# A change to a kernel

A Trainium2 kernel in raw Bass. Each change is traced through the code before it is run; then its result is given, and at the end why.

## The inputs

The reference program's inputs, by name, type and shape:

~~~text
x: float32 [4, 1024, 256]
cond_1024: float32 [4, 256]
ctx_1024: float32 [4, 64, 256]
L0_xcond_w_ada: float32 [256, 2304]
L0_xcond_b_ada: float32 [2304]
L0_xcond_w_qkv: float32 [256, 768]
L0_xcond_b_qkv: float32 [768]
L0_xcond_w_so: float32 [256, 256]
L0_xcond_b_so: float32 [256]
L0_xcond_w_q: float32 [256, 256]
L0_xcond_b_q: float32 [256]
L0_xcond_w_kv: float32 [256, 512]
L0_xcond_b_kv: float32 [512]
L0_xcond_w_co: float32 [256, 256]
L0_xcond_b_co: float32 [256]
L0_xcond_w_m1: float32 [256, 2048]
L0_xcond_b_m1: float32 [2048]
L0_xcond_w_m2: float32 [1024, 256]
L0_xcond_b_m2: float32 [256]
L1_xcond_Wq: float32 [256, 256]
L1_xcond_bq: float32 [256]
L1_xcond_Wkv: float32 [256, 512]
L1_xcond_bkv: float32 [512]
L1_xcond_Wp: float32 [256, 256]
L1_xcond_bp: float32 [256]
L1_xcond_Wss_q: float32 [256, 512]
L1_xcond_bss_q: float32 [512]
L1_xcond_Wss_kv: float32 [256, 512]
L1_xcond_bss_kv: float32 [512]
~~~

## The kernel

This version passes the check below. Parts that the changes do not touch are left out, as marked.

~~~python
from contextlib import ExitStack
import concourse.bass as bass
from concourse import mybir
F32 = mybir.dt.float32
F32R = mybir.dt.float32r
BF16 = mybir.dt.bfloat16
ALU = mybir.AluOpType
ACT = mybir.ActivationFunctionType
AX_X = mybir.AxisListType.X
P = 128
B, L, C = 4, 1024, 256
LC = 64
H, D = 16, 16
SHIFT = 64
HID = 1024
TOPK = 16
KC = C // P
HPC = P // D
PAIRS = H // 2
RG = 4
RP = P // RG
W = 4
BT = W * P
BLKS = L // BT
J = HID // P
SCORE_SCALE = 1.0 / D ** 0.5
REPLACED = -3.0e38
# ... lines 28 to 32 left out
for _name, _n in (("shift", NMOD * KC), ("scale", NMOD * KC), ("qk", 2 * KC), ("q2", KC), ("k0", KC),
# ... lines 34 to 43 left out
def bank_order():
# ... lines 45 to 49 left out
            yield (*key, k)
    def window(n, w):
        yield ("mT", n, w)
# ... lines 53 to 59 stand in the diff
            yield ("y", layer, n, u)
    def scores(n, halves=(0, 1)):
        for u in halves:
            yield from by_row_group("S", n, u)
# ... lines 64 to 211 left out
class Chain:
    def __init__(self, eng, sem):
        self.eng, self.sem, self.n = eng, sem, 0
    def step(self, instruction):
        self.n += 1
        instruction.then_inc(self.sem, 1)
    def wait(self):
        self.eng.wait_ge(self.sem, self.n)
def build(nc, t_in, out):
    ctx = ExitStack()
    with ctx:
        def sb(name, shape, dt=F32):
            return ctx.enter_context(nc.sbuf_tensor(name, shape, dt))
        def sem(name):
            return ctx.enter_context(nc.semaphore(name))
# ... lines 227 to 251 left out
        pair_mask = sb("pair_mask", [P, 2 * D])
# ... lines 253 to 264 left out
        vpad = sb("vpad", [P, W, PAIRS, 4 * D])
        arena = sb("arena", [P, 12288])
        oT = sb("oT", [P, KC, BT])
# ... lines 268 to 274 left out
        mTs = sb("mTs", [P, BT], F32R)
        mTs3 = sb("mTs3", [P, BT], F32R)
        rden = sb("rden", [P, 2, BT])
# ... lines 278 to 290 stand in the diff
        q2T = q3T = qk[:, KC:, :]
        sa = rden
        w_q3, w_p = w_last[:, 0], w_last[:, 1]
# ... lines 294 to 297 left out
        def divided(layer, n):
            return oT_self if (layer, n) == (4, BLOCKS - 2) else oT
# ... lines 300 to 303 left out
        def cols(ap, at, k, n):
            return ap[:, at:at + k * n].rearrange("p (k n) -> p k n", k=k)
        m2_flat = w_m2[:].rearrange("p j n -> p (j n)")
        ada_first = cols(m2_flat, 0, KC, 3 * C)
        keysT = cols(m2_flat, KC * 3 * C, KC, B * LC)
        ada_rest = cols(arena, 4096, KC, 6 * C)
# ... lines 310 to 316 stand in the diff
        ctx_rows = rden[:, 1, :].rearrange("p (t n) -> p t n", t=B // 2)
        gate_in, row_in = (negm3[:].rearrange("p t r n -> p (t r n)")[:, i * C:(i + 1) * C] for i in range(2))
        gate_out = top[:].rearrange("p h n -> p (h n)")
# ... lines 320 to 358 left out
        s_xh = [sem(f"tiles_normalised{n}") for n in range(5)]
        s_xb = [sem(f"bias{n}_added") for n in range(5)]
        s_rd1 = sem("self_denominators")
# ... lines 362 to 367 stand in the diff
        s_mv_last, s_rstd_last = sem("last_half_moments_done"), sem("last_half_rstd_done")
        s_dve, s_pool, s_act = sem("vector_step"), sem("gpsimd_step"), sem("scalar_step")
        def ps(key):
            return bank[PLACE[key][0]][:]
        def fill_wait(pe, key):
            b, n = PLACE[key]
            if n:
                pe.wait_ge(drained[b], n)
        def filled_wait(eng, key):
            b, n = PLACE[key]
            eng.wait_ge(filled[b], n + 1)
# ... lines 379 to 381 left out
        def fill(ins, key):
            ins.then_inc(filled[PLACE[key][0]], 1)
        def drain(ins, key):
            ins.then_inc(drained[PLACE[key][0]], 1)
# ... lines 386 to 388 left out
        def _(sp):
# ... lines 390 to 489 left out
            for a in range(2, BLOCKS):
                c, b, batch = a - 1, a - 2, a // BLKS
                if a % BLKS == 0:
                    filled_wait(sp, ("y", 1, a - 1, 1))
# ... lines 494 to 497 left out
                if a % BLKS == 0:
                    sp.wait_ge(s_gated[2], batch)
                    load_gate(0, batch)
                    filled_wait(sp, ("S", c, 1, RG - 1))
# ... lines 502 to 506 left out
                else:
                    filled_wait(sp, ("y", 2, b, 1))
                    load(w_co[:], wv("w_co"), s_w[1])
                    load_values(0, batch)
                    filled_wait(sp, ("y", 3, b, 1))
# ... lines 512 to 529 left out
        def _(pool):
            own = Chain(pool, s_pool)
            def layer_rstd(layer, n, tiles=W):
# ... lines 533 to 535 left out
                own.wait()
                nc.gpsimd.tensor_tensor(rstd[:, layer, 0:tiles], veps[:, layer, 0:tiles], minus_half[:, 0:tiles],
                                        ALU.pow).then_inc(s_rstd[layer], 1)
            def half_rstd(layer, u, done):
                pool.wait_ge(s_mv[layer] if u else s_mv_last, BLOCKS if u else 1)
                tiles = slice(2 * u, 2 * u + 2)
                own.step(nc.gpsimd.tensor_scalar(veps[:, layer, tiles], mv[:, layer, tiles, 1], EPS1, 0.0, ALU.add, ALU.add))
                own.wait()
                nc.gpsimd.tensor_tensor(rstd[:, layer, tiles], veps[:, layer, tiles], minus_half[:, 0:2], ALU.pow).then_inc(done, 1)
            def add_bias(layer, n):
# ... lines 546 to 550 left out
                nc.gpsimd.tensor_tensor(dst, dst, row.unsqueeze(1).to_broadcast([P, W, C]), ALU.add).then_inc(s_xb[layer], 1)
            def gate_weight(layer, batch):
                w, chunks = ((w_so, KC), (w_co, KC), (w_m2, J))[layer]
                pool.wait_ge(s_grow[layer], 32 * (batch + 1))
                pool.wait_ge(s_w[layer], 16 * (batch + 1))
                for k in range(0, chunks, KC):
                    i = nc.gpsimd.tensor_tensor(w[:, k:k + KC, :], w[:, k:k + KC, :],
                                                gate[:].unsqueeze(1).to_broadcast([P, KC, C]), ALU.mult)
# ... lines 559 to 568 stand in the diff
            layer_rstd(1, 0)
            layer_rstd(0, 0, B // 2)
            add_bias(1, 0)
            gate_weight(0, 0)
            layer_rstd(2, 0)
            layer_rstd(1, 1)
# ... lines 575 to 589 stand in the diff
                layer_rstd(3, b)
                add_bias(3, b)
# ... lines 592 to 619 stand in the diff
                half_rstd(4, u, s_rstd[4] if u else s_rstd_last)
            add_bias(4, c)
        @block.scalar
        def _(act):
            own = Chain(act, s_act)
            def exp_tables():
                nc.scalar.preload_act_table_set("natural_log_exp_and_others")
            def modulated(layer, n):
                table = {1: cur_front, 2: cur_middle, 4: cur_back}[layer][:, :, MOD_OF[layer]]
                for k in range(KC):
                    key = ("T", layer, n, k)
                    filled_wait(act, key)
                    drain(nc.scalar.activation(hT[:, k, :], ps(key), ACT.Identity,
                                               bias=table[:, 0, k:k + 1], scale=table[:, 1, k:k + 1]), key)
            def modulated_and_rounded(n):
                act.wait_ge(s_cur_back, 16 * (n // BLKS + 1))
                table = cur_back[:, :, MLP]
                for k in range(KC):
                    key = ("T", 3, n, k)
                    filled_wait(act, key)
                    nc.scalar.activation(qr[:, k, :], ps(key), ACT.Identity,
                                         bias=table[:, 0, k:k + 1], scale=table[:, 1, k:k + 1]).then_inc(s_qr, 1)
                for k in range(KC):
                    key = ("T", 3, n, k)
                    drain(nc.scalar.activation(h3T[:, k, :], ps(key), ACT.Identity,
                                               bias=table[:, 0, k:k + 1], scale=table[:, 1, k:k + 1]), key)
            def biased(dst, key, n):
                filled_wait(act, key)
                drain(nc.scalar.activation(dst, ps(key), ACT.Identity, bias=chan[:, n:n + 1]), key)
# ... lines 649 to 651 left out
            def project_qk(n):
                for k in range(KC):
                    key = ("qk", n, k)
                    filled_wait(act, key)
# ... lines 656 to 658 left out
                    drain(i, key)
                for k in range(KC):
                    biased(kT[:, k, :], ("qk", n, KC + k), CB["qk"] + KC + k)
            def self_denominator(n, w):
                key = ("PV", n, w)
                filled_wait(act, key)
# ... lines 665 to 667 left out
                own.step(nc.scalar.activation(r, ps(key)[:, KC * P:], ACT.Ln))
                own.wait()
                nc.scalar.activation(r, r, ACT.Exp, scale=-1.0).then_inc(s_rd1, 1)
            def window(n, w):
                key = ("mT", n, w)
                filled_wait(act, key)
                drain(nc.scalar.activation(mTs[:, w * P:(w + 1) * P], ps(key)[:, 0:P], ACT.Copy), key)
                for r in range(RG):
                    key = ("B", n, w, r)
                    filled_wait(act, key)
                    drain(nc.scalar.activation(pT_self[:, w % 2, 4 * r:4 * r + 4, :], ps(key).rearrange("p (h q) -> p h q", h=4),
                                               ACT.Exp, scale=SCORE_SCALE), key)
            def query(n):
                for k in range(KC):
                    biased(q2T[:, k, :], ("q2", n, k), CB["q2"] + k)
            def last_query(n):
# ... lines 684 to 691 stand in the diff
                        key = ("S", n, u, r)
                        filled_wait(act, key)
                        drain(nc.scalar.activation(S_rows[:, 2 * u:2 * u + 2, :, r, :],
                                                   ps(key).rearrange("p (t c n) -> p t c n", t=2, c=KC), ACT.Copy), key)
            def take_probs(n, tiles=range(W)):
                pT = probs_of(2, n)
                for t in tiles:
                    for k in range(KC):
                        key = ("TP", n, t, k)
# ... lines 701 to 706 stand in the diff
                    key = ("D", layer, n, k)
                    filled_wait(act, key)
                    drain(nc.scalar.activation(r[:, k, :], ps(key), ACT.Ln), key)
                    drained_wait(act, key)
                    nc.scalar.activation(r[:, k, :], r[:, k, :], ACT.Exp, scale=-1.0).then_inc(s_rd[layer], 1)
            def silu(n, j):
# ... lines 713 to 715 left out
                filled_wait(act, key)
                drain(nc.scalar.activation(sa[:, j % 2, :], ps(key), ACT.Silu, bias=chan[:, CB["m1"] + j:CB["m1"] + j + 1]), key)
            def last_exps(n):
                pT = probs_of(4, n)
                key = ("mT3", n)
                filled_wait(act, key)
                drain(nc.scalar.activation(mTs3[:], ps(key), ACT.Copy), key)
                for k in range(KC):
                    for r in range(RG):
                        key = ("B3", n, k, r)
                        filled_wait(act, key)
                        drain(nc.scalar.activation(pT[:, RG * k + r, :], ps(key), ACT.Exp, scale=SCORE_SCALE), key)
            def early_keys_in(a):
                for k in range(KC):
                    key = ("kT", a, k)
                    filled_wait(act, key)
# ... lines 732 to 735 left out
                    drain(i, key)
            def first():
# ... lines 738 to 747 left out
                filled_wait(act, ("mod1",))
                drain(nc.scalar.activation(mod_rows, ps(("mod1",)), ACT.Copy), ("mod1",))
# ... lines 750 to 755 left out
                for k in range(KC):
                    key = ("Tc", k)
                    filled_wait(act, key)
                    for batch in range(B):
                        r = slice(batch * LC, (batch + 1) * LC)
                        i = nc.scalar.activation(srcT[1][:, k, r], ps(key)[:, r], ACT.Identity,
                                                 bias=mod[:, batch, 0, XKV, k:k + 1], scale=mod[:, batch, 1, XKV, k:k + 1])
                    drain(i, key)
# ... lines 764 to 766 left out
            def second():
                act.wait_ge(s_cur_middle, 16)
                act.wait_ge(s_keys_stored, 32)
                modulated(2, 0)
# ... lines 771 to 774 left out
                topk_exp(0, 0)
                act.wait_ge(s_m1_in, 16)
                for k in range(KC):
                    nc.scalar.activation(w_m1[:, k, :], m1_in[:, k, :], ACT.Copy).then_inc(s_m1_round, 1)
                window(1, 0)
                window(1, 1)
                topk_exp(0, 1)
# ... lines 782 to 796 stand in the diff
                front_in(a)
                take_scores(c)
                project_qk(a)
                modulated_and_rounded(b)
# ... lines 801 to 807 stand in the diff
                topk_exp(c, 2)
                window(a, 0)
                window(a, 1)
                self_denominator(a, 0)
# ... lines 812 to 823 stand in the diff
                filled_wait(act, key)
                table = cur_back[:, :, XQ]
                for k in range(KC):
                    i = nc.scalar.activation(hT[:, k, tokens], ps(key)[:, 2 * k * P:2 * (k + 1) * P], ACT.Identity,
                                             bias=table[:, 0, k:k + 1], scale=table[:, 1, k:k + 1])
                drain(i, key)
            def last_half_query(u):
                key, tokens = ("qV", u), slice(2 * u * P, 2 * (u + 1) * P)
                filled_wait(act, key)
# ... lines 833 to 836 left out
                drain(i, key)
            def last_half_exps(n, u):
                tokens = slice(2 * u * P, 2 * (u + 1) * P)
                pT = probs_of(4, n).rearrange("p (k r) q -> p r k q", r=RG)
                key = ("mV", u)
                filled_wait(act, key)
                drain(nc.scalar.activation(mTs3[:, tokens], ps(key)[:, 0:2 * P], ACT.Copy), key)
                for r in range(RG):
                    key = ("BV", u, r)
                    filled_wait(act, key)
                    drain(nc.scalar.activation(pT[:, r, :, tokens], ps(key).rearrange("p (k q) -> p k q", k=KC),
                                               ACT.Exp, scale=SCORE_SCALE), key)
            def last_half_denominator(n, u):
                key = ("DV", u)
                r = reciprocals(4, n)[:, :, 2 * u * P:2 * (u + 1) * P]
                filled_wait(act, key)
                drain(nc.scalar.activation(r, ps(key).rearrange("p (k q) -> p k q", k=KC), ACT.Ln), key)
                drained_wait(act, key)
                nc.scalar.activation(r, r, ACT.Exp, scale=-1.0).then_inc(s_rd[4], 1)
            def last():
# ... lines 857 to 882 stand in the diff
                for j in range(J):
                    silu(c, j)
# ... lines 885 to 899 left out
        def _(dve):
            own = Chain(dve, s_dve)
# ... lines 902 to 905 left out
            def moments_done(layer, tiles):
                own.wait()
# ... lines 908 to 910 left out
            def normalise_tiles(layer, dst, src, tiles):
                for t in range(tiles):
                    nc.vector.tensor_scalar(dst[:, t, :], src[:, t, :], mv[:, layer, t, 0:1], rstd[:, layer, t:t + 1],
                                            ALU.subtract, ALU.mult).then_inc(s_xh[layer], 1)
            def normalise(layer, n, reader=None):
                dve.wait_ge(s_rstd[layer], n + 1)
                if reader:
                    filled_wait(dve, ("T", *reader, KC - 1))
# ... lines 919 to 923 left out
            def residual(layer, n, u):
# ... lines 925 to 930 left out
                filled_wait(dve, key)
                tiles = slice(2 * u, 2 * u + 2)
                src = xin[:, tiles] if layer == 1 else x[:, slot, tiles]
                drain(nc.vector.tensor_tensor(x[:, slot, tiles], ps(key).rearrange("p (t n) -> p t n", t=2), src, ALU.add), key)
# ... lines 935 to 941 left out
            def take_values(n, u):
                key = ("v", n, u)
                filled_wait(dve, key)
                for i in range(2):
                    dst = vpad[:, 2 * u + i].rearrange("p h (s n) -> p h s n", n=D)[:, :, 0:4:3, :]
                    ins = nc.vector.tensor_tensor(
                        dst, ps(key)[:, i * C:(i + 1) * C].rearrange("p (h s n) -> p h s n", s=2, n=D),
                        rows[:, 0, :].rearrange("p (h s n) -> p h s n", s=2, n=D), ALU.add)
                drain(ins, key)
            def window_max(n, w):
                for r in range(RG):
                    key = ("A", n, w, r)
                    filled_wait(dve, key)
                    drain(nc.vector.tensor_reduce(negm[:, w, r, 0:4], ps(key).rearrange("p (h n) -> p h n", h=4),
                                                  AX_X, ALU.max, negate=True), key)
            def window_divide(n, w):
                key = ("PV", n, w)
                dve.wait_ge(s_rd1, n * W + w + 1)
                drain(nc.vector.tensor_tensor(oT_self[:, :, w * P:(w + 1) * P], ps(key)[:, 0:KC * P].rearrange("p (c n) -> p c n", c=KC),
                                              rden_self[:, w % 2, :].rearrange("p (c n) -> p c n", c=KC), ALU.mult), key)
            def cross_divide(layer, n, chunks=range(KC)):
                r, dst = reciprocals(layer, n), divided(layer, n)
                for k in chunks:
                    key = ("O", layer, n, k)
                    filled_wait(dve, key)
# ... lines 967 to 983 stand in the diff
                        scores = Sh[:, h, :] if s < 2 else left[:, h, :]
                        if s % 2 == 0:
                            i = nc.vector.max(eight, scores)
                        else:
# ... lines 988 to 993 stand in the diff
                for k in range(KC):
                    drained_wait(dve, ("T", 3, n, k))
                    nc.vector.tensor_tensor(h_low[:, k, :], h3T[:, k, :], qr[:, k, :], ALU.subtract).then_inc(s_h_low, 1)
            def gated_linear(n, j):
                drained_wait(dve, ("ua", n, j))
                key = ("ub", n, j)
                filled_wait(dve, key)
                at = CB["m1"] + J + j
                drain(nc.vector.scalar_tensor_tensor(hid[:, j, :], ps(key), chan[:, at:at + 1], sa[:, j % 2, :],
                                                     ALU.add, ALU.mult), key)
            def last_max(n, halves=(0, 1)):
                for u in halves:
                    for r in range(RG):
                        key = ("A3", n, u, r)
                        filled_wait(dve, key)
                        drain(nc.vector.tensor_reduce(negm3[:, 2 * u:2 * u + 2, r, 0:4],
                                                      ps(key).rearrange("p (t h n) -> p t h n", t=2, h=4),
                                                      AX_X, ALU.max, negate=True), key)
# ... lines 1012 to 1021 left out
            def early_values(a, u):
                key = ("vc", a, u)
                filled_wait(dve, key)
# ... lines 1025 to 1027 left out
                drain(nc.vector.tensor_tensor(v, ps(key).rearrange("p (b n) -> p b n", b=2),
# ... lines 1029 to 1031 left out
                nc.vector.tensor_tensor(v, v, pair_mask[:].unsqueeze(1).to_broadcast([P, 2 * PAIRS, 2 * D]),
                                        ALU.mult).then_inc(s_vals, 1)
# ... lines 1034 to 1036 left out
            def first_modulations():
                filled_wait(dve, ("mod0",))
# ... lines 1039 to 1047 left out
            def other_modulations():
                filled_wait(dve, ("modT",))
# ... lines 1050 to 1058 left out
            def gates():
                key = ("gate",)
                filled_wait(dve, key)
                dve.wait_ge(s_gate_in, 6 * 16)
                own.step(nc.vector.tensor_tensor(gate_out, ps(key)[:, 0:C], gate_in, ALU.add))
                own.wait()
                dve.sem_inc(drained[PLACE[key][0]], 1)
                dve.sem_inc(s_gate, 1)
                nc.vector.tensor_tensor(row_out, gate_out, row_in, ALU.mult).then_inc(s_gate, 1)
            def first():
# ... lines 1069 to 1073 left out
                nc.vector.tensor_tensor(q_bias[:], chan[:, CB["qk"]:CB["qk"] + KC].unsqueeze(1).to_broadcast([P, 2, KC]),
                                        parity[:].unsqueeze(2).to_broadcast([P, 2, KC]), ALU.mult).then_inc(s_q_bias, 1)
# ... lines 1076 to 1078 left out
                nc.vector.tensor_copy(head_rows[:], head_select[:].unsqueeze(2).to_broadcast([P, RG, P])).then_inc(s_const_ready, 1)
# ... lines 1080 to 1107 left out
            def second():
# ... lines 1109 to 1113 left out
                topk(0, 0, (3,))
                window_max(1, 0)
                topk(0, 0, (4,))
                window_max(1, 1)
                topk(0, 1, (0, 1))
                window_max(1, 2)
                topk(0, 1, (2,))
                window_divide(1, 0)
                window_max(1, 3)
                topk(0, 1, (3, 4))
                window_divide(1, 1)
                topk(0, 2, (0, 1))
                window_divide(1, 2)
                topk(0, 2, (2,))
                window_divide(1, 3)
                topk(0, 2, (3, 4))
                residual_moments(1, 1)
                topk(0, 3, (0,))
                normalise(2, 1, (1, 1))
# ... lines 1133 to 1139 stand in the diff
                normalise(3, b, (1, a))
                topk(c, 0, (0, 1, 2))
                take_values(a, 0)
                input_rest(b)
                take_values(a, 1)
                topk(c, 0, (3, 4))
                for j in range(J):
                    gated_linear(b, j)
                    if j < 5:
                        topk(c, 1, (j,))
                window_max(a, 0)
                window_max(a, 1)
                topk(c, 2, (0, 1))
                residual_moments(3, b, (0,))
                topk(c, 2, (2, 3))
# ... lines 1155 to 1158 left out
                topk(c, 2, (4,))
                window_divide(a, 0)
                topk(c, 3, (0, 1))
                window_divide(a, 1)
# ... lines 1163 to 1170 stand in the diff
                residual_moments(1, a)
                normalise(2, a, (4, b))
            def last_half_moments(n, u):
# ... lines 1174 to 1176 left out
                own.wait()
# ... lines 1178 to 1180 left out
            def last_half_normalise(n, u):
                if u:
                    dve.wait_ge(s_rstd[4], n + 1)
                else:
                    dve.wait_ge(s_rstd_last, 1)
                    filled_wait(dve, ("T", 3, n, KC - 1))
                for t in range(2 * u, 2 * u + 2):
                    nc.vector.tensor_scalar(xh[:, t, :], x[:, n % SLOTS, t, :], mv[:, 4, t, 0:1], rstd[:, 4, t:t + 1],
                                            ALU.subtract, ALU.mult).then_inc(s_xh[4], 1)
            def last_half_divide(n, u):
                key, tokens = ("OV", u), slice(2 * u * P, 2 * (u + 1) * P)
                filled_wait(dve, key)
                dve.wait_ge(s_rd[4], n * KC + u + 1)
                drain(nc.vector.tensor_tensor(oT[:, :, tokens], ps(key).rearrange("p (k q) -> p k q", k=KC),
# ... lines 1195 to 1203 stand in the diff
                normalise(3, b, (2, c))
                topk(c, 0, (3,))
                input_rest(b)
                topk(c, 0, (4,))
                for j in range(J):
                    gated_linear(b, j)
                    if j < 5:
                        topk(c, 1, (j,))
                    elif j == 5:
                        topk(c, 2, (0,))
                topk(c, 2, (1, 2, 3))
                residual_moments(3, b, (0,))
                topk(c, 2, (4,))
                topk(c, 3, (0,))
                residual_moments(3, b, (1,))
                topk(c, 3, (1,))
# ... lines 1220 to 1226 stand in the diff
                residual(4, b, 0)
                input_rest(c)
                residual(4, b, 1)
# ... lines 1230 to 1246 left out
        def _(pe):
            def mm(dst, lhsT, rhs, start, stop):
                return nc.tensor.matmul(dst, lhsT, rhs, start=start, stop=stop)
# ... lines 1250 to 1255 left out
            def transposed(layer, n):
                for k in range(KC):
                    key = ("T", layer, n, k)
                    fill_wait(pe, key)
# ... lines 1260 to 1264 left out
            def layer_inputs(layer, n, outputs):
                for first in range(0, len(outputs), 2):
                    for k in range(KC):
                        if first == 0:
                            drained_wait(pe, ("T", layer, n, k))
                        for key, w, at in outputs[first:first + 2]:
                            if k == 0:
                                fill_wait(pe, key)
# ... lines 1273 to 1277 left out
            def v_in(n):
                for u in range(2):
                    key = ("v", n, u)
                    fill_wait(pe, key)
# ... lines 1282 to 1286 left out
            def scores_for_max(n, w):
# ... lines 1288 to 1290 left out
                for r in range(RG):
                    fill_wait(pe, ("A", n, w, r))
# ... lines 1293 to 1299 left out
            def window(n, w):
                tokens = slice(w * P, (w + 1) * P)
                key = ("mT", n, w)
                fill_wait(pe, key)
                drained_wait(pe, ("A", n, w, RG - 1))
                fill(nc.tensor.transpose(ps(key)[:, 0:P], negm[:, w].rearrange("p r n -> p (r n)"), ident[:]), key)
                for r in range(RG):
                    fill_wait(pe, ("B", n, w, r))
# ... lines 1308 to 1319 left out
            def window_values(n, w):
                key = ("PV", n, w)
                fill_wait(pe, key)
# ... lines 1323 to 1335 left out
            def project(layer, n):
                w, src, chunks = {1: (w_so, oT_self, KC), 2: (w_co, oT, KC), 3: (w_m2, hid, J), 4: (w_p, divided(layer, n), KC)}[layer]
# ... lines 1338 to 1343 left out
                elif (layer, n) != (4, BLOCKS - 1):
                    drained_wait(pe, ("O", layer, n, KC - 1))
                for u in range(2):
# ... lines 1347 to 1349 left out
                    fill_wait(pe, key)
                    for i_ in range(2):
                        t = 2 * u + i_
                        for k in range(chunks):
                            i = mm(ps(key)[:, i_ * C:(i_ + 1) * C], src[:, k, t * P:(t + 1) * P], w[:, k, :],
                                   k == 0, k == chunks - 1)
                    fill(i, key)
            def query(n):
                layer_inputs(2, n, [(("q2", n, k), w_q2, k * P) for k in range(KC)])
            def scores(n, halves=(0, 1)):
                pe.wait_ge(s_k[0], 16 * (n // BLKS + 1))
                drained_wait(pe, ("q2", n, KC - 1))
                for u in halves:
                    for r in range(RG):
                        fill_wait(pe, ("S", n, u, r))
                    for t in range(2):
                        for k in range(KC):
                            at, tokens = (t * KC + k) * P, slice((2 * u + t) * P, (2 * u + t + 1) * P)
                            for r in range(RG):
                                key = ("S", n, u, r)
                                i = mm(ps(key)[:, at:at + P], q2T[rows_of(r), k, tokens], kbd0[rows_of(r), k, :], True, True)
                                if (t, k) == (1, KC - 1):
                                    fill(i, key)
            def values(layer, n, chunks=range(KC)):
                vals, pT = (vbd0 if layer == 2 else vbd1), probs_of(layer, n)
# ... lines 1375 to 1385 stand in the diff
                        i = mm(ps(key)[32 * p:32 * p + 32, :], vals[:, 4 * k + p, :], pT[:, 4 * k + p, :], True, True)
                    fill(i, key)
            def probs(n, tiles=range(W)):
                for t in tiles:
                    pe.wait_ge(s_prob, n * W + t + 1)
                    for k in range(KC):
                        key = ("TP", n, t, k)
                        fill_wait(pe, key)
                        for p in range(4):
                            at = (4 * k + p) * P
                            i = nc.tensor.transpose(ps(key)[:, p * P:(p + 1) * P], S[:, t, at:at + P], ident[:])
                        fill(i, key)
            def mlp_in(n):
                def rounded_input(key, at, wait):
                    fill_wait(pe, key)
                    for w in (w_m1, m1_low):
                        for k in range(KC):
                            if wait and w is w_m1:
                                pe.wait_ge(s_qr, n * KC + k + 1)
                            mm(ps(key), w[:, k, at:at + P], qr[:, k, :], w is w_m1 and k == 0, False)
                def rest_of_input(key, at, wait):
                    for k in range(KC):
                        if wait:
# ... lines 1409 to 1420 left out
            def last_for_max(n, u):
# ... lines 1422 to 1424 left out
                for r in range(RG):
                    fill_wait(pe, ("A3", n, u, r))
# ... lines 1427 to 1434 left out
            def last_scores(n):
                def products(k):
                    for r in range(RG):
                        fill_wait(pe, ("B3", n, k, r))
# ... lines 1439 to 1447 left out
                fill_wait(pe, key)
# ... lines 1449 to 1456 left out
            def early_keys(a):
                pe.wait_ge(s_kvin[a], 32)
                for k in range(KC):
                    key = ("kT", a, k)
                    fill_wait(pe, key)
                    fill(channels(ps(key)[:, 0:B * LC], lambda i: w_kv[a][:, i, k * P:(k + 1) * P], lambda i: srcT[a][:, i, :]), key)
            def early_values(a, u):
                key = ("vc", a, u)
                fill_wait(pe, key)
# ... lines 1466 to 1481 left out
            def other_modulations():
                key = ("mod1",)
                fill_wait(pe, key)
# ... lines 1485 to 1493 left out
            def modulations_transposed():
                key = ("modT",)
                fill_wait(pe, key)
# ... lines 1497 to 1500 left out
            def gates():
                key = ("gate",)
                fill_wait(pe, key)
# ... lines 1504 to 1508 left out
            def context_transposed():
                pe.wait_ge(s_xh[0], B // 2)
                for k in range(KC):
                    key = ("Tc", k)
                    fill_wait(pe, key)
# ... lines 1514 to 1607 left out
            def last_half_transposed(n, u):
                key = ("TV", u)
                fill_wait(pe, key)
# ... lines 1611 to 1616 left out
            def last_half_query(u):
                key, tokens = ("qV", u), slice(2 * u * P, 2 * (u + 1) * P)
                drained_wait(pe, ("TV", u))
                fill_wait(pe, key)
# ... lines 1621 to 1624 left out
            def last_half_scores(n, u):
                tokens = slice(2 * u * P, 2 * (u + 1) * P)
                key = ("mV", u)
                fill_wait(pe, key)
# ... lines 1629 to 1632 left out
                for r in range(RG):
                    fill_wait(pe, ("BV", u, r))
# ... lines 1635 to 1647 left out
            def last_half_values(n, u):
                pT, tokens = probs_of(4, n), slice(2 * u * P, 2 * (u + 1) * P)
                drained_wait(pe, ("BV", u, RG - 1))
                for key, w in ((("DV", u), None), (("OV", u), vbd1)):
                    fill_wait(pe, key)
# ... lines 1653 to 1700 left out
def kernel(**inputs):
# ... lines 1702 to 1706 left out
    def cols(v):
        return v.reshape(-1, P).T
# ... lines 1709 to 1742 left out
~~~

## The check

Each version is built for the chip and then run in the instruction-level simulator with its race detector on. The run must end, and the outputs must be finite and agree with the reference within bounds. A version can fail by a data race, a semaphore race, a deadlock, NaN or inf, wrong values, a read of memory that it has not written, or a refusal by the build. The simulator fills memory that was never written with NaN and refuses most reads of bytes that still belong to an earlier tile.

## Change 1, to the kernel above

~~~diff
--- before.py
+++ after.py
@@ -53,7 +53,8 @@
         yield from by_row_group("B", n, w)
     def values(layer, n, chunks=range(KC)):
         for k in chunks:
-            yield ("D", layer, n, k)
+            if layer == 4:
+                yield ("D", layer, n, k)
             yield ("O", layer, n, k)
     def project(layer, n):
         for u in range(2):
@@ -278,13 +279,16 @@
         rden_self = sb("rden_self", [P, 2, KC * P])
         top = sb("top", [P, H, TOPK])
         left = sb("left", [P, H, LC])
-        eS = sb("eS", [P, H, LC])
+        exps = sb("exps", [P, H * (LC + TOPK)])
+        topk_sum = sb("topk_sum", [P, H])
         kbd0 = sb("kbd0", [P, KC, P])
         kbd1 = sb("kbd1", [P, KC, P])
         vbd0 = sb("vbd0", [P, PAIRS, 2 * D])
         vbd1 = sb("vbd1", [P, PAIRS, 2 * D])
         pT_self = arena[:, 0:4096].rearrange("p (n h q) -> p n h q", n=2, h=H)
         S = arena[:, 4096:8192].rearrange("p (t n) -> p t n", t=W)
+        eS = exps[:, 0:H * LC].rearrange("p (h n) -> p h n", h=H)
+        eS_top = exps[:, H * LC:].rearrange("p (h n) -> p h n", h=H)
         S_rows = arena[:, 4096:8192].rearrange("p (t c r n) -> p t c r n", t=W, c=KC, r=RG)
         hid = arena[:, 8192:12288].rearrange("p (j n) -> p j n", j=J)
         kT = qk[:, 0:KC, :]
@@ -310,7 +314,7 @@
         v_out = [cols(arena, 4096 + KC * 6 * C, B, C),
                  w_last[:].rearrange("p a k n -> p (a k n)").rearrange("p (b n) -> p b n", b=B)]
         m1_in = cols(arena, 8192, KC, 2 * HID)
-        w_ss = [cols(left[:].rearrange("p h n -> p (h n)"), 0, KC, 2 * C), cols(eS[:].rearrange("p h n -> p (h n)"), 0, KC, 2 * C)]
+        w_ss = [cols(left[:].rearrange("p h n -> p (h n)"), 0, KC, 2 * C), cols(exps, 0, KC, 2 * C)]
         w_kv = [cols(x[:, 0].rearrange("p t n -> p (t n)"), 0, KC, 2 * C), cols(oT[:].rearrange("p k n -> p (k n)"), 0, KC, 2 * C)]
         x1 = x[:, 1].rearrange("p t n -> p (t n)").rearrange("p (a k n) -> p a k n", a=2, k=KC)
         srcT = [x1[:, 0], x1[:, 1]]
@@ -362,6 +366,8 @@
         s_rd = [sem(f"cross_denominators{n}") for n in range(5)]
         s_top8 = sem("top8_done")
         s_dif = sem("max_subtracted")
+        s_top16, s_sum = sem("top16_done"), sem("topk_sums_inverted")
+        s_masked = sem("topk_exps_masked")
         s_exp = sem("topk_exp_done")
         s_prob = sem("topk_probs_done")
         s_store = [sem(f"stored{i}") for i in range(SLOTS)]
@@ -559,10 +565,16 @@
                 i.then_inc(s_gated[layer], 1)
             def subtract_max(n, t):
                 pool.wait_ge(s_top8, n * W + t + 1)
-                if n + t:
-                    pool.wait_ge(s_prob, n * W + t)
-                nc.gpsimd.tensor_tensor(eS[:], S[:, t, :].rearrange("p (h n) -> p h n", h=H),
+                nc.gpsimd.tensor_tensor(eS, S[:, t, :].rearrange("p (h n) -> p h n", h=H),
                                         top[:, :, 0:1].to_broadcast([P, H, LC]), ALU.subtract).then_inc(s_dif, 1)
+            def subtract_max_top(n, t):
+                pool.wait_ge(s_top16, n * W + t + 1)
+                nc.gpsimd.tensor_tensor(eS_top, top[:], top[:, :, 0:1].to_broadcast([P, H, TOPK]), ALU.subtract).then_inc(s_dif, 1)
+            def normalise_probs(n, t):
+                pool.wait_ge(s_sum, n * W + t + 1)
+                pool.wait_ge(s_masked, n * W + t + 1)
+                Sh = S[:, t, :].rearrange("p (h n) -> p h n", h=H)
+                nc.gpsimd.tensor_tensor(Sh, Sh, topk_sum[:].unsqueeze(2).to_broadcast([P, H, LC]), ALU.mult).then_inc(s_prob, 1)
             nc.gpsimd.memset(negm3[:].rearrange("p t r n -> p (t r n)"), 0.0).then_inc(s_gate_zero, 1)
             own.step(nc.gpsimd.memset(minus_half[:], -0.5))
             own.wait()
@@ -575,15 +587,23 @@
             add_bias(2, 0)
             add_bias(1, 1)
             subtract_max(0, 0)
+            subtract_max_top(0, 0)
             gate_weight(1, 0)
             pool.wait_ge(s_m1_round, KC)
             for k in range(KC):
                 nc.gpsimd.tensor_tensor(m1_low[:, k, :], m1_in[:, k, :], w_m1[:, k, :], ALU.subtract).then_inc(s_m1_split, 1)
+            normalise_probs(0, 0)
             subtract_max(0, 1)
+            subtract_max_top(0, 1)
             gate_weight(2, 0)
+            normalise_probs(0, 1)
             subtract_max(0, 2)
+            subtract_max_top(0, 2)
+            normalise_probs(0, 2)
             subtract_max(0, 3)
             layer_rstd(2, 1)
+            subtract_max_top(0, 3)
+            normalise_probs(0, 3)
             for a in range(2, BLOCKS):
                 c, b, batch = a - 1, a - 2, a // BLKS
                 layer_rstd(1, a)
@@ -592,28 +612,44 @@
                 add_bias(1, a)
                 subtract_max(c, 0)
                 add_bias(2, c)
+                subtract_max_top(c, 0)
                 if a % BLKS:
                     gate_weight(1, batch)
                 else:
                     gate_weight(0, batch)
+                normalise_probs(c, 0)
                 subtract_max(c, 1)
+                subtract_max_top(c, 1)
+                normalise_probs(c, 1)
                 subtract_max(c, 2)
+                subtract_max_top(c, 2)
                 layer_rstd(4, b)
                 add_bias(4, b)
+                normalise_probs(c, 2)
                 subtract_max(c, 3)
                 if a % BLKS:
                     gate_weight(2, batch)
+                subtract_max_top(c, 3)
+                normalise_probs(c, 3)
                 layer_rstd(2, a)
             b, c = BLOCKS - 2, BLOCKS - 1
             add_bias(2, c)
             subtract_max(c, 0)
             layer_rstd(3, b)
+            subtract_max_top(c, 0)
             add_bias(3, b)
+            normalise_probs(c, 0)
             subtract_max(c, 1)
+            subtract_max_top(c, 1)
+            normalise_probs(c, 1)
             subtract_max(c, 2)
+            subtract_max_top(c, 2)
+            normalise_probs(c, 2)
             subtract_max(c, 3)
             layer_rstd(4, b)
             add_bias(4, b)
+            subtract_max_top(c, 3)
+            normalise_probs(c, 3)
             layer_rstd(3, c)
             add_bias(3, c)
             for u in range(2):
@@ -684,8 +720,8 @@
                 for k in range(KC):
                     biased(q3T[:, k, :], ("q3", n, k), CB["q3"] + k)
             def topk_exp(n, t):
-                act.wait_ge(s_dif, n * W + t + 1)
-                nc.scalar.activation(eS[:], eS[:], ACT.Exp, scale=SCORE_SCALE).then_inc(s_exp, 1)
+                act.wait_ge(s_dif, 2 * (n * W + t + 1))
+                nc.scalar.activation(exps[:], exps[:], ACT.Exp, scale=SCORE_SCALE).then_inc(s_exp, 1)
             def take_scores(n, halves=(0, 1)):
                 for u in halves:
                     for r in range(RG):
@@ -701,6 +737,11 @@
                         filled_wait(act, key)
                         drain(nc.scalar.activation(pT[:, 4 * k:4 * k + 4, t * P:(t + 1) * P],
                                                    ps(key).rearrange("p (h q) -> p h q", h=4), ACT.Copy), key)
+            def take_cross(n, chunks=range(KC)):
+                for k in chunks:
+                    key = ("O", 2, n, k)
+                    filled_wait(act, key)
+                    drain(nc.scalar.activation(oT[:, k, :], ps(key), ACT.Copy), key)
             def cross_denominator(layer, n, chunks=range(KC)):
                 r = reciprocals(layer, n)
                 for k in chunks:
@@ -782,15 +823,15 @@
                 self_denominator(1, 0)
                 window(1, 2)
                 self_denominator(1, 1)
-                topk_exp(0, 2)
                 window(1, 3)
                 self_denominator(1, 2)
                 self_denominator(1, 3)
+                topk_exp(0, 2)
                 topk_exp(0, 3)
             def full(a):
                 c, b = a - 1, a - 2
                 take_probs(b)
-                cross_denominator(2, b)
+                take_cross(b)
                 act.wait_ge(s_cur_middle, 16 * (c // BLKS + 1))
                 modulated(2, c)
                 query(c)
@@ -801,7 +842,7 @@
                 topk_exp(c, 0)
                 for j in range(J):
                     silu(b, j)
-                    if j == 3:
+                    if j == 4:
                         exp_tables()
                         topk_exp(c, 1)
                 exp_tables()
@@ -812,12 +853,12 @@
                 modulated(4, b)
                 window(a, 2)
                 last_query(b)
-                topk_exp(c, 3)
                 self_denominator(a, 1)
                 window(a, 3)
                 self_denominator(a, 2)
                 last_exps(b)
                 cross_denominator(4, b)
+                topk_exp(c, 3)
                 self_denominator(a, 3)
             def last_half_in(u):
                 key, tokens = ("TV", u), slice(2 * u * P, 2 * (u + 1) * P)
@@ -857,26 +898,26 @@
                 b, c = BLOCKS - 2, BLOCKS - 1
                 take_probs(b)
                 modulated(2, c)
-                cross_denominator(2, b, (0,))
+                take_cross(b, (0,))
                 query(c)
                 take_scores(c, (0,))
-                cross_denominator(2, b, (1,))
+                take_cross(b, (1,))
                 take_scores(c, (1,))
                 modulated_and_rounded(b)
                 topk_exp(c, 0)
                 for j in range(J):
                     silu(b, j)
-                    if j == 3:
+                    if j == 4:
                         exp_tables()
                         topk_exp(c, 1)
                 exp_tables()
                 topk_exp(c, 2)
                 take_probs(c, range(W - 1))
+                modulated(4, b)
                 topk_exp(c, 3)
-                modulated(4, b)
                 last_query(b)
                 take_probs(c, (W - 1,))
-                cross_denominator(2, c)
+                take_cross(c)
                 last_exps(b)
                 cross_denominator(4, b)
                 modulated_and_rounded(c)
@@ -967,17 +1008,24 @@
                     dve.wait_ge(s_rd[layer], n * KC + k + 1)
                     drain(nc.vector.tensor_tensor(dst[:, k, :], ps(key), r[:, k, :], ALU.mult), key)
             def topk(n, t, steps):
-                Sh = S[:, t, :].rearrange("p (h n) -> p h n", h=H)
+                Sh, at = S[:, t, :].rearrange("p (h n) -> p h n", h=H), n * W + t
                 for s in steps:
                     if s == 0:
                         drained_wait(dve, ("S", n, t // 2, RG - 1))
                     elif s == 1:
-                        dve.wait_ge(s_top8, n * W + t + 1)
+                        dve.wait_ge(s_top8, at + 1)
+                    elif s == 3:
+                        dve.wait_ge(s_top16, at + 1)
                     else:
                         own.wait()
                     if s == 4:
-                        dve.wait_ge(s_exp, n * W + t + 1)
-                        nc.vector.scalar_tensor_tensor(Sh, left[:], REPLACED, eS[:], ALU.is_equal, ALU.mult).then_inc(s_prob, 1)
+                        dve.wait_ge(s_exp, at + 1)
+                        if at:
+                            dve.wait_ge(s_prob, at)
+                        own.step(nc.vector.tensor_reduce(topk_sum[:], eS_top, AX_X, ALU.add))
+                        own.wait()
+                        nc.vector.reciprocal(topk_sum[:], topk_sum[:]).then_inc(s_sum, 1)
+                        nc.vector.scalar_tensor_tensor(Sh, left[:], REPLACED, eS, ALU.is_equal, ALU.mult).then_inc(s_masked, 1)
                         continue
                     for h in range(H):
                         eight = top[:, h, 0:8] if s < 2 else top[:, h, 8:16]
@@ -988,6 +1036,8 @@
                             i = nc.vector.match_replace(left[:, h, :], eight, scores, REPLACED)
                     if s == 0:
                         i.then_inc(s_top8, 1)
+                    elif s == 2:
+                        i.then_inc(s_top16, 1)
                     else:
                         own.step(i)
             def input_rest(n):
@@ -1133,7 +1183,6 @@
                 topk(0, 3, (1, 2, 3, 4))
             def full(a):
                 c, b = a - 1, a - 2
-                cross_divide(2, b)
                 first_moments(a)
                 residual_moments(2, b)
                 normalise(1, a, (2, c))
@@ -1163,8 +1212,9 @@
                 last_max(b)
                 topk(c, 3, (2,))
                 window_divide(a, 2)
-                topk(c, 3, (3, 4))
+                topk(c, 3, (3,))
                 cross_divide(4, b)
+                topk(c, 3, (4,))
                 window_divide(a, 3)
                 residual(4, b, 0)
                 residual(4, b, 1)
@@ -1195,9 +1245,7 @@
                                               reciprocals(4, n)[:, :, tokens], ALU.mult), key)
             def last():
                 b, c = BLOCKS - 2, BLOCKS - 1
-                cross_divide(2, b, (0,))
                 topk(c, 0, (0,))
-                cross_divide(2, b, (1,))
                 topk(c, 0, (1,))
                 residual_moments(2, b)
                 topk(c, 0, (2,))
@@ -1220,7 +1268,6 @@
                 normalise(4, b, (3, b))
                 topk(c, 3, (2, 3, 4))
                 last_max(b)
-                cross_divide(2, c)
                 residual_moments(2, c)
                 normalise(3, c, (4, b))
                 cross_divide(4, b)
@@ -1375,11 +1422,12 @@
                 pe.wait_ge(s_v[0 if layer == 2 else 1], 16 * (n // BLKS + 1))
                 for k in chunks:
                     drained_wait(pe, ("TP", n, W - 1, k) if layer == 2 else ("B3", n, k, RG - 1))
-                    key = ("D", layer, n, k)
-                    fill_wait(pe, key)
-                    for p in range(4):
-                        i = mm(ps(key)[32 * p:32 * p + 32, :], pair_mask[:], pT[:, 4 * k + p, :], True, True)
-                    fill(i, key)
+                    if layer == 4:
+                        key = ("D", layer, n, k)
+                        fill_wait(pe, key)
+                        for p in range(4):
+                            i = mm(ps(key)[32 * p:32 * p + 32, :], pair_mask[:], pT[:, 4 * k + p, :], True, True)
+                        fill(i, key)
                     key = ("O", layer, n, k)
                     fill_wait(pe, key)
                     for p in range(4):
~~~

### Trace

1. The diff by hunk.
- `bank_order.values`: layer 2 loses its `D` keys.
- Buffers: `exps` [P,1280], `topk_sum` [P,16], views `eS` (0:1024) and `eS_top` (1024:1280). `w_ss[1]` views `exps`.
- Semaphores `s_top16`, `s_sum`, `s_masked`.
- Pool: `subtract_max` loses its `s_prob` wait; `subtract_max_top` and `normalise_probs` are new and placed per tile.
- Scalar: `topk_exp` waits for twice the count and covers all of `exps`; `take_cross` replaces layer 2's `cross_denominator`; some `topk_exp` calls move.
- Vector: `topk` steps 2, 3 and 4 change; layer 2's `cross_divide` goes; `cross_divide(4, b)` moves before step 4 of tile 3.
- PE: the layer 2 denominator matmul goes.

2. Shapes. `cols(exps, 0, KC, 2 * C)` takes 2*512 = 1024 columns of 1280, so the weight view stays clear of `eS_top`. `eS_top` is [P,16,16], reduced on X to `topk_sum` [P,16]. Growth is 256*4 + 64 = 1088 bytes per partition; the total cannot be formed from the printed lines. The Pool operands are all SBUF, which the Trainium skill's GPSIMD page requires, since that engine cannot reach PSUM. The PSUM read of `take_cross` is on ScalarE.

3. Can `s_dif` be met early? Tile 0: `subtract_max` gives 1, `subtract_max_top` gives 2, and `topk_exp(0,0)` waits for 2. The third increment is `subtract_max(0,1)`, behind `normalise_probs(0,0)`. Middle tile at=9 waits for 20. The last tile, at=4*BLOCKS-1, waits for 8*BLOCKS. Each tile adds exactly two. All 1280 columns are written before the Exp reads them.

4. Is `eS` overwritten while read? `subtract_max` no longer waits on `s_prob`. In every Pool sequence `normalise_probs` of the preceding tile comes first, and it waits `s_sum >= at+1` and `s_masked >= at+1`. The masked instruction is the reader of `eS`; the reciprocal behind `s_sum` follows the reduce that reads `eS_top`, with `own.wait()` between. Both also follow `s_exp`. Across blocks, `normalise_probs(c, 3)` precedes the next `subtract_max(c, 0)`. The removed wait is covered.

5. Is `top` overwritten under the Pool's read? Step 0 of the next tile follows step 4 of this one on Vector, and step 4 waits `s_exp >= at+1`, hence both subtractions. Step 2's last `max` gives `s_top16`; step 3 waits for it before replacing in `left`. Step 3 does `own.step`, and step 4 takes the `else` with `own.wait()`. The same-engine dependencies have semaphores; the Trainium skill's VectorE page says that the DRAIN alone does not make a read-after-write safe.

6. Is `topk_sum` safe? Step 4 waits `s_prob >= at` for at > 0, so the Pool's former multiplication has read it. The reduce completes before the reciprocal, and the Pool starts after `s_sum`. The multiplication writes `S` in place after `s_masked`; PE's `probs` waits `s_prob >= at+1`, which the Pool now gives once per tile. `take_scores` of the next block rewrites `S` only after ACT's `take_probs` has seen the transposes.

7. Values. `eS_top` holds score minus maximum for the 16 kept entries; its first exponential is 1, so the sum is at least 1. The mask keeps those same entries of head h, and `topk_sum[:, h]` multiplies all 64 columns of head h. That equals the old division after the value product, apart from rounding. `take_cross` copies into `oT` without another division. The sum is right.

8. Deadlock in `second`. Vector runs step 2 of (0,2), then `window_divide(1,3)`, then steps 3 and 4. ACT does `self_denominator(1,3)` before `topk_exp(0,2)`; the denominator needs `window_divide(1,1)`, which is earlier on Vector. Pool's `layer_rstd(2,1)` between the two (0,3) subtractions depends on `residual_moments(1,1)`, before `topk(0,3,(0,))`; `normalise(2,1)` then gets its rstd and step 2 follows. No cycle.

9. Deadlock in `full`. `silu` 0 to 4 precede `topk_exp(c,1)`. Vector does `gated_linear` 0 to 4 and steps 0 to 3 before step 4, so silu 4 has its slot after `gated_linear` 2. Pool has `normalise_probs(c,0)` before `subtract_max(c,1)`, and step 4 of (c,0) is before the MLP. For tile 3, ACT exponentiates after `cross_denominator(4,b)`; Vector has steps 2 and 3, then `cross_divide(4,b)`, then step 4. The denominator needs only `last_max`, which is earlier. `self_denominator(a,3)` follows, then `window_divide(a,3)`. `add_bias(4,b)` is ahead of `normalise_probs(c,2)`; its normalisation must be in unprinted Vector lines ahead of `topk(c,2,(4,))`, since `last_max(b)` needs it soon after.

10. `last`. Pool's `subtract_max_top(c,0)` follows `layer_rstd(3,b)`, which needs y 2. ACT drains O(2,b,1) with no Vector help but a score half already taken. `add_bias(3,b)` before `normalise_probs(c,0)` matches `normalise(3,b)` before step 3. For tile 3, ACT does `modulated(4,b)` first; Vector has `normalise(4,b)` before step 2 and Pool has `layer_rstd(4,b)` before the top subtraction. This order closes.

11. PSUM rotation. PE and `bank_order` drop the same keys. Each O is filled once and drained once. Four successive row-group keys keep their relative order; the allocation lines themselves are left out, as is most PE ordering.

12. Could ACT overwrite `oT` while project 4 reads it? Vector formerly wrote it after `residual(4, …)`. ACT now waits for O(2,b,k) filled. The Trainium skill's TensorE page says matmuls complete in program order, so a project 4 issued before `values(2,b)` is finished. The PE sequence is left out, but `divided` moves exactly (4, BLOCKS-2) to `oT_self`, which fits that order elsewhere. Vector's later layer 4 write follows `residual_moments(2,b)`, which waits for project 2. `sa = rden` loses only layer 2 users.

13. Weighing: the riskiest new access is ACT's write of `oT`, closed by the filled wait on O(2,b,k) and PE order, with a residue in unprinted lines. Exponential buffers close on `s_sum` and `s_masked`. No fault follows from the printed lines; the forecast is that the version passes.

Verdict before the run: it passes the check (chance of passing: 80 in 100).

### Result

The version passed the check. It also gave the right result on a Trainium2 chip.

## Why change 1 passed

A near version deadlocked:

~~~text
DeadlockException: Deadlock detected!
simulate(): machine quiescent with 56 timeline(s) still parked — deadlock:
  core 0 I-128: parked on SemWait { wait: SyncWait { sync_type: semaphore, id: 105, ant_name: Some("filled5"), wait_mode: sem_ge_imm, wait_value: Some(16), wait_reg: None }, receive_overhead_ns: 0 }
  core 0 I-2713: parked on SemWait { wait: SyncWait { sync_type: semaphore, id: 191, ant_name: Some("self_denominators"), wait_mode: sem_ge_imm, wait_value: Some(7), wait_reg: None }, receive_overhead_ns: 7 }
[cut]
~~~

From that version to this one:

~~~diff
--- before.py
+++ after.py
@@ -824,8 +824,8 @@
                 window(1, 2)
                 self_denominator(1, 1)
-                topk_exp(0, 2)
                 window(1, 3)
                 self_denominator(1, 2)
                 self_denominator(1, 3)
+                topk_exp(0, 2)
                 topk_exp(0, 3)
             def full(a):
~~~

The easiest place to break is `second` on ScalarE. `topk_exp(0, 2)` now waits for `s_dif` at 2*(2+1) = 6. The sixth increment comes from `subtract_max_top(0, 2)`, which waits for `s_top16` at 3, given by `topk(0, 2, (2,))`. On VectorE that call follows `window_divide(1, 2)`, which waits for `s_rd1` at 1*4+2+1 = 7. Only `self_denominator(1, 2)` gives the seventh.

The near version placed `topk_exp(0, 2)` ahead of `self_denominator(1, 2)`, so ScalarE waited for VectorE and VectorE for ScalarE. The message shows this: I-2713 is parked on "self_denominators" with value 7. I-128 on "filled5" is likely downstream.

Here `topk_exp(0, 2)` follows `self_denominator(1, 3)`. Counts 7 and 8 are given first, `window_divide(1, 2)` runs, and step 2 of tile 2 gives the third `s_top16`, on which `subtract_max_top(0, 2)` gives the sixth `s_dif`. The original kernel could keep the early position because its exponential needed only `s_dif` 3, from `s_top8`; step 0 of tile 2 comes before `window_divide(1, 2)`.

The rule comes from the code: an in-order engine must not wait for work that follows its own later increment. The buffers hold too: `normalise_probs` waits for `s_sum` and `s_masked` before the next `subtract_max`.

The trace in hindsight. The forecast was right. Step 8 decided it: it placed `self_denominator(1,3)` before `topk_exp(0,2)`. It left out the critical link, that step 2 of (0,2) sits behind `window_divide(1, 2)` and its wait for 7.

Step 9 is false in "The denominator needs only `last_max`": `values` also waits for `s_v` and the drained `("B3", n, k, RG - 1)`, the latter given by `last_exps(b)`, which stands earlier on ScalarE.

Steps 9, 11 and 12 rested on left-out lines: the normalisation ahead of `topk(c, 2, (4,))`, the bank allocation, and PE order for `oT`. The simulator pass settles those doubts for this schedule there; the chip run separately gave the right result.

To carry over. When a wait is moved from an early producer step to a later one, as here from `s_top8` to `s_top16`, list what the producing engine does between the two steps and check that none of it needs an increment issued after the wait on the waiting engine.
